# A change to a kernel

A Trainium2 kernel in raw Bass. Each change is traced through the code before it is run; then its result is given, and at the end why.

## The inputs

From the reference program:

~~~python
kernel_name = 'mk_recurrent_d2_jaxref_r8_34a7ce'
~~~

The reference program's inputs, by name, type and shape:

~~~text
L0_attn_x: float32 [4, 1024, 128]
L0_attn_k1: float32 [16, 128]
L0_attn_k2: float32 [16, 128]
L0_attn_k3: float32 [16, 128]
L0_attn_a1: float32 [16, 64, 1]
L0_attn_a2: float32 [16, 64, 1]
L0_attn_b1: float32 [16, 64, 1]
L0_attn_b2: float32 [16, 64, 1]
L0_attn_c: float32 [16, 64, 1]
L0_attn_value_weight: float32 [16, 128, 64]
L0_attn_output_weight: float32 [16, 128, 64]
L0_ffn_norm_w: float32 [128]
L0_ffn_w_macro: float32 [4, 128]
L0_ffn_w_micro: float32 [4, 2, 128]
L0_ffn_w1: float32 [8, 256, 128]
L0_ffn_w2: float32 [8, 128, 256]
L1_attn_rby: float32 [3]
L1_attn_Wq: float32 [128, 128]
L1_attn_bq: float32 [128]
L1_attn_Wk: float32 [128, 128]
L1_attn_bk: float32 [128]
L1_attn_Wv: float32 [128, 128]
L1_attn_bv: float32 [128]
L1_attn_Wo: float32 [128, 128]
L1_attn_bo: float32 [128]
L1_attn_ln_gamma: float32 [128]
L1_attn_ln_beta: float32 [128]
L1_ffn_wqkv: float32 [2, 128, 1536]
L1_ffn_q_scale: float32 [2, 64]
L1_ffn_k_scale: float32 [2, 64]
L1_ffn_wo: float32 [2, 512, 128]
L1_ffn_ln_g: float32 [2, 128]
L1_ffn_ln_b: float32 [2, 128]
L1_ffn_w1: float32 [2, 128, 682]
L1_ffn_b1: float32 [2, 682]
L1_ffn_w2: float32 [2, 341, 128]
L1_ffn_b2: float32 [2, 128]
~~~

## The kernel

This version passes the check below. Parts that the changes do not touch are left out, as marked.

~~~python
from contextlib import ExitStack
import numpy as np
import concourse.bass as bass
from concourse import mybir
from concourse.alu_op_type import AluOpType as ALU
ACT = mybir.ActivationFunctionType
F32 = mybir.dt.float32
BF16 = mybir.dt.bfloat16
I32 = mybir.dt.int32
AX = mybir.AxisListType.X
B, N, W = 4, 1024, 128
P = 128
T = N // P
HALF = 512
H0, A0 = 16, 64
NPOS = 64
HA = H0 * A0
CH = HA // P
E, F = 8, 256
NG, EPG = 4, 2
LOOPS = 2
FC = E * F // P
H1, DK = 16, 8
GH, NGRP = 4, 4
TERMS = 9
KM = 96
MROW = 96
HL, DL, WIN = 8, 64, 64
INNER = HL * DL
HID = W * 4 * 2 // 3
DEPTH = 2
HC = [(c, min(P, HID - c)) for c in range(0, HID, P)]
KEYS = WIN + P
TWO_PI = 2.0 * np.pi
MAGIC = 1.5 * 2.0 ** 23
RSQRT_SEED = float(0x5F3759DF)
PM = 0.1 * float(np.sin(2.0 * np.pi * 0.25))
EPS_ADAPTIVE = 0.1 * float(np.sin(2.0 * np.pi * 0.5))
ENGINES = 4
def build(nc, d, out):
    with ExitStack() as ctx:
        def sb(name, shape, dt=F32):
            return ctx.enter_context(nc.sbuf_tensor(name, shape, dt))
        def sem(name):
            return ctx.enter_context(nc.semaphore(name))
        PS = ctx.enter_context(nc.psum_tensor("PS", [P, 8, HALF], F32))
        def pair(i):
            return PS[:, i:i + 2, :].rearrange("p a n -> p (a n)")
        res = {}
# ... lines 50 to 82 left out
        def take(shape, dt=F32, at=None):
            n = int(np.prod(shape))
            words = n if dt == F32 else (n + 1) // 2
            if at is None:
                at = used[0]
                used[0] += words
            assert at + words <= 22528, (shape, at, words)
            v = arena[:, at:at + words]
            if dt == BF16:
                v = v.bitcast(BF16)
            names = " ".join(f"d{i}" for i in range(len(shape)))
            return v.rearrange(f"p ({names}) -> p {names}", **{f"d{i}": s for i, s in enumerate(shape)})
# ... lines 95 to 128 left out
        sw = take([T])
        um = take([T, NG])
        ue = take([T, NG])
        first = take([T, NG])
        comb = take([T, NG, EPG])
        used[0] = 0
        QS = take([2, GH, N], BF16)
        KS = take([2, GH, N], BF16)
        vaug = take([T, H1, 32])
        pb_at = used[0]
        pb = take([8, N])
        at = pb_at
        qkf = take([2, N], F32, at); at += 2 * N
        qkr = take([2, N], F32, at); at += 2 * N
        qk3 = take([2, 3, N], BF16, at)
        on = tmp[:].rearrange("p t w -> p (t w)")
        den_t = tmp2[:].rearrange("p t w -> p (t w)")
        o_t = xT[:]
        mxp = take([2, GH, T, 2])
        mneg = take([2, GH * T])
        mrs = take([2, P])
        msp = take([2, 3, P], BF16)
        used[0] = 0
        kz = take([HL, WIN + N])
        qT = take([4, N])
        vl = take([T, INNER])
        ssq = take([4, 2 * HL])
        rq = take([4, 2 * HL])
        rqt = take([4, 2 * HL])
        ml = take([2, 4])
        sl = take([3, 4])
        rl = take([3, 4])
        after = used[0]
        pl = take([3, WIN + 4 * KEYS])
        ptA = take([2, 4, P])
        ptB = take([2, 4, P])
        olT = x_in[:].rearrange("p (q c) n -> p q c n", c=4)
# ... lines 166 to 169 left out
        qk_sq = part[2:4]
        used[0] = HL * (WIN + N)
        gl = take([2, N])
        hg = take([3, N])
        names = """x_loaded xn_tile xnT_ps xnT lg clipped ex rs den_ps ab v_ps cv u cum_ps csb t1 o oT_ps oT s_ps s
        xr xrT_ps xrT rt rt_read rt_in rt_ex up_ps hs y ym z g0 x1 xn2
        xa xaT_ps xaT q_ps k_ps v1_ps qkf bf1 r1 bf2 bf3 vaug scr_w scr_done qs_loaded mx_ps mx mneg mT_ps msp m_scr m_row
        st_ps p pv on on_moved otn op_ps x2 s1
        sh_ps hcp_v hcp_a hT_ps hT qkv_ps sq rotb rqe qkr kq_ps kq vl s_lps ml p_exp pn ssq rq0 rot padded pt_ps pt o_lps ol olT_ps olT ol_ps xf
        ffn_tile f_ps g_ps a_ps gl hg y2_ps xb gfin obuf out_done
        cleared dve_step act_step pool_step arrive""".split()
        S = {n: sem(n) for n in names}
        go = sem("go")
        S0 = {n: sem(n) for n in "w_loaded k_loaded dve0 pool0 act0 u_ready sn p_ps p_read2".split()}
        def stepper(eng, s):
            n = [0]
            def link(ins):
                n[0] += 1
                ins.then_inc(s, 1)
                eng.wait_ge(s, n[0])
            return link
        def bc(v, shape, axis):
            return v.unsqueeze(axis).broadcast_to(shape)
        def meet(eng, b):
            eng.drain().then_inc(S["arrive"], 1)
            eng.wait_ge(go, b + 1)
        block = ctx.enter_context(nc.Block())
        @block.sync
        def _(sp):
            for name, _, _ in RESIDENT:
                sp.dma_start(res[name][:], d[name]).then_inc(S0["w_loaded"], 16)
            sp.dma_start(nrow, d["nrow"]).then_inc(S0["k_loaded"], 16)
            sp.dma_start(rot_src, d["rot_src"]).then_inc(S0["k_loaded"], 16)
            sp.dma_start(band_f, d["band"]).then_inc(S0["k_loaded"], 16)
            scr_qk, scr_m = d["scr_qk"], d["scr_m"]
            with sp.Fori(0, B) as b:
                xb_ = d["x"][bass.ds(b, 1)].rearrange("a (t p) w -> p (a t) w", p=P)
                ob_ = out[bass.ds(b, 1)].rearrange("a (t p) w -> p (a t) w", p=P)
                sp.dma_start(x_in[:], xb_).then_inc(S["x_loaded"], 16)
                for qk in range(2):
                    for i in range(3):
                        sp.wait_ge(S["bf%d" % (i + 1)], qk + 1)
                        sp.dma_start(scr_qk[qk, i], qk3[:, qk, i, :]).then_inc(S["scr_w"], 16)
                sp.wait_ge(S["scr_w"], 96)
                def load_group(g):
                    if g >= 2:
                        sp.wait_ge(S["on"], g - 1)
                    for qk, dst in ((0, QS), (1, KS)):
                        for i in range(3):
                            for j in range(3):
                                part = i if qk == 0 else j
                                src = scr_qk[qk, part].rearrange("(h c) n -> c h n", c=DK)
                                row = DK * (3 * i + j)
                                sp.dma_start(dst[row:row + DK, g % 2], src[:, GH * g:GH * g + GH])\
                                    .then_inc(S["qs_loaded"], 16)
                def load_max(g):
                    sp.wait_ge(S["msp"], g + 1)
                    sp.dma_start(scr_m[g % 2].rearrange("i (r c) -> r i c", c=P), msp[0:GH * T, g % 2])\
                        .then_inc(S["m_scr"], 16)
                    sp.wait_ge(S["m_scr"], 16 * (g + 1))
                    sp.dma_start(QS[MROW:MROW + 3, g % 2], scr_m[g % 2].rearrange("i (h n) -> i h n", n=N))\
                        .then_inc(S["m_row"], 16)
                def move_out(g):
                    sp.wait_ge(S["on"], g + 1)
                    for j in range(GH):
                        h = GH * g + j
                        sp.dma_start(o_t[DK * h:DK * h + DK], on[32 * j:32 * j + DK]).then_inc(S["on_moved"], 16)
                        sp.dma_start(den_t[DK * h:DK * h + DK], on[32 * j + DK:32 * j + 2 * DK])\
                            .then_inc(S["on_moved"], 16)
# ... lines 239 to 256 left out
        def _(pool):
            with pool.Fori(0, B) as b:
# ... lines 259 to 269 left out
                pool.wait_ge(S["x1"], 1)
                pool.memset(QS[64:P], 0.0).then_inc(S["cleared"], 1)
                pool.wait_ge(S["cleared"], 1)
                pool.memset(KS[64:96], 0.0).then_inc(S["cleared"], 1)
                pool.wait_ge(S["cleared"], 2)
                pool.memset(KS[96:P], 1.0).then_inc(S["cleared"], 1)
                pool.wait_ge(S["cleared"], 3)
                pool.memset(vaug[:, :, :, DK:32], 1.0).then_inc(S["cleared"], 1)
# ... lines 278 to 281 left out
                for l in range(DEPTH):
                    for t in range(T + 2):
# ... lines 284 to 288 left out
                        if t >= 2:
                            k = u - 2
                            pool.wait_ge(S["rot"], k + 1)
                            pool.wait_ge(S["rqe"], k + 1)
                            v = qk_a[k % 4].rearrange("p (h c) -> p h c", c=DL)
                            pool.tensor_tensor(v, v, bc(rq[:, k % 4], [P, 2 * HL, DL], 2), ALU.mult)\
# ... lines 295 to 305 left out
        def _(act):
            act.wait_ge(S0["dve0"], 1)
            for i in range(2):
                for c in range(CH):
                    n = i * CH + c
                    act.wait_ge(S0["u_ready"], n + 1)
                    if n >= 2:
                        act.wait_ge(S0["p_ps"], n - 1)
                    act.activation(sinb[:, n % 2], u_a[:, n % 2], ACT.Sin, scale=6.283185).then_inc(S0["sn"], 1)
            act.wait_ge(S0["u_ready"], 2 * CH + 1)
            act.activation(pe_tok.rearrange("p t (f s) -> p t f s", s=2)[:, :, :, 0], ang, ACT.Sin)\
# ... lines 317 to 319 left out
            act.wait_ge(S0["p_read2"], 1)
            act.activation(p2e[:], p2s, ACT.Exp).then_inc(S0["act0"], 1)
            act.wait_ge(S0["act0"], 3)
            with act.Fori(0, B) as b:
                link = stepper(act, S["act_step"])
                for i in range(2):
                    act.wait_ge(S["xnT_ps"], 4 * i + 4)
                    act.copy(xT[:, i * HALF:i * HALF + HALF], PS[:, 6 + i, :]).then_inc(S["xnT"], 1)
                act.wait_ge(S["clipped"], 1)
                act.activation(ex, cl, ACT.Exp).then_inc(S["ex"], 1)
                for t in range(T):
                    act.wait_ge(S["cum_ps"], t + 1)
# ... lines 332 to 343 left out
                for l in range(LOOPS):
                    for i in range(2):
                        act.wait_ge(S["xrT_ps"], 8 * l + 4 * i + 4)
                        act.activation(xT[:, i * HALF:i * HALF + HALF], PS[:, i, :], ACT.Identity,
                                       scale=res["norm_w"][:, 0:1]).then_inc(S["xrT"], 1)
                    act.wait_ge(S["rt_in"], l + 1)
                    act.activation(re, re, ACT.Exp).then_inc(S["rt_ex"], 1)
                    for c in range(FC):
                        n = l * FC + c
# ... lines 353 to 358 left out
                for i in range(2):
                    act.wait_ge(S["xaT_ps"], 4 * i + 4)
                    act.copy(xT[:, i * HALF:i * HALF + HALF], PS[:, i, :]).then_inc(S["xaT"], 1)
                for qk in range(2):
                    act.wait_ge(S["q_ps" if qk == 0 else "k_ps"], 1)
                    if qk == 0:
                        act.activation(qkf[:, 0], pair(2), ACT.Identity, bias=bqc, scale=cq).then_inc(S["qkf"], 1)
                    else:
                        act.activation(qkf[:, 1], pair(4), ACT.Identity, bias=res["bk"][:, 0:1]).then_inc(S["qkf"], 1)
                for qk in range(2):
                    act.wait_ge(S["qkf"], qk + 1)
                    act.copy(qk3[:, qk, 0], qkf[:, qk]).then_inc(S["bf1"], 1)
                for qk in range(2):
                    act.wait_ge(S["r1"], qk + 1)
                    act.copy(qk3[:, qk, 1], qkr[:, qk]).then_inc(S["bf2"], 1)
                act.wait_ge(S["scr_w"], 96)
                for g in range(NGRP):
                    for kt in range(T):
                        for j in range(GH):
                            n = (g * T + kt) * GH + j
                            act.wait_ge(S["st_ps"], n + 1)
                            if n >= 8:
                                act.wait_ge(S["pv"], n // GH - 1)
                            act.activation(pb[:, n % 8], pair(2 * (n % 2)), ACT.Exp).then_inc(S["p"], 1)
                    act.wait_ge(S["pv"], (g + 1) * T)
                    if g:
# ... lines 385 to 387 left out
                for l in range(DEPTH):
                    src = xn2 if l == 0 else xf
                    if l:
                        act.wait_ge(S["xf"], 2 * T * l)
                    act.copy(tmp[:, :, 0:64], src[:, :, 0:64]).then_inc(S["hcp_a"], 1)
                    for i in range(2):
                        act.wait_ge(S["hT_ps"], 16 * l + 4 * i + 4)
                        act.copy(xT[:, i * HALF:i * HALF + HALF], PS[:, 1 + i, :]).then_inc(S["hT"], 1)
                    if l == 0:
                        act.wait_ge(S["cleared"], 5)
                    for t in range(T + 3):
                        u = l * T + t
                        if t < T:
                            act.wait_ge(S["rotb"], u + 1)
                            if u >= 2:
                                act.wait_ge(S["ssq"], u - 1)
                            act.activation(qk_sq[u % 2], pair(2 * (t % 2)), ACT.Square).then_inc(S["sq"], 1)
                            act.copy(vl[:, t], PS[:, 4 + t % 2, :]).then_inc(S["vl"], 1)
                        if 1 <= t <= T:
                            k = (u - 1) % 4
                            act.wait_ge(S["ssq"], u)
                            act.activation(rqt[:, k], ssq[:, k], ACT.Ln).then_inc(S["act_step"], 1)
                            act.wait_ge(S["act_step"], u)
                            act.activation(rq[:, k], rqt[:, k], ACT.Exp, scale=-0.5).then_inc(S["rq0"], 1)
                        if t >= 3:
                            k, tt = u - 3, t - 3
                            act.wait_ge(S["kq_ps"], 2 * k + 1)
                            act.copy(qT[:, :, P * tt:P * tt + P], PS[:, 6, :].rearrange("p (c n) -> p c n", c=4))\
                                .then_inc(S["kq"], 1)
                            act.wait_ge(S["kq_ps"], 2 * k + 2)
                            for r in range(2):
                                act.copy(kz.rearrange("p (c r) n -> p r c n", r=2)[64 * r:64 * r + 64, r, :,
                                                                                   WIN + P * tt:WIN + P * tt + P],
                                         PS[64 * r:64 * r + 64, 7, :].rearrange("p (c n) -> p c n", c=4))\
                                    .then_inc(S["kq"], 1)
                    act.wait_ge(S["padded"], 2 * (l + 1))
                    for u in range(2 * T + 4):
                        n = 2 * T * l + u
                        if u >= 5 and u % 2 == 1:
                            q = (n - 5) // 2
                            act.wait_ge(S["o_lps"], n - 3)
                            if q >= 2:
# ... lines 430 to 432 left out
                        if u < 2 * T:
# ... lines 434 to 436 left out
                            for k in range(4):
                                act.activation(pl[:, n % 3, WIN + KEYS * k:WIN + KEYS * (k + 1)],
                                               PS[:, 2 * (n % 2) + k // 2, KEYS * (k % 2):KEYS * (k % 2) + KEYS],
                                               ACT.Exp, bias=ml[:, n % 2, k:k + 1],
                                               accum_out=sl[:, n % 3, k:k + 1]).then_inc(S["p_exp"], 1)
                        if 2 <= u <= 2 * T + 1:
# ... lines 443 to 453 left out
                    for i in range(2):
                        act.wait_ge(S["hT_ps"], 16 * l + 8 + 4 * i + 4)
                        act.activation(xT[:, i * HALF:i * HALF + HALF], PS[:, 1 + i, :], ACT.Identity,
                                       bias=res["ln_b"][:, l:l + 1], scale=res["ln_g"][:, l:l + 1])\
                            .then_inc(S["hT"], 1)
# ... lines 459 to 469 left out
        def _(dve):
# ... lines 471 to 475 left out
            def link(ins):
                k0[0] += 1
                ins.then_inc(S0["dve0"], 1)
                dve.wait_ge(S0["dve0"], k0[0])
# ... lines 480 to 495 left out
            link(dve.tensor_scalar(res["pe_base"][:], res["pe_base"][:], sc[:, 5:6], None, ALU.mult))
            link(dve.reciprocal(res["pe_base"][:], res["pe_base"][:]))
            link(dve.tensor_tensor(ang, bc(res["pos"][:], [P, T, W // 2], 2), bc(res["pe_base"][:], [P, T, W // 2], 1),
                                   ALU.mult))
# ... lines 500 to 502 left out
            link(dve.scalar_tensor_tensor(ang, ang_k, -(TWO_PI - 6.28125), ang, ALU.mult, ALU.add))
            link(dve.tensor_scalar(ang, ang, 3.1415925, -3.1415925, ALU.min, ALU.max))
            link(dve.tensor_scalar(ang_k, ang, -1.0, None, ALU.mult))
            link(dve.tensor_tensor(ang_k, ang_k, ang, ALU.min))
            dve.tensor_scalar(ang_k, ang_k, float(np.pi / 2), None, ALU.add).then_inc(S0["u_ready"], 1)
            link(dve.tensor_scalar(sc[:, 6:7], rby[:, 0:1], 0.1, 1.0, ALU.mult, ALU.add))
            link(dve.tensor_scalar(sc[:, 7:8], rby[:, 1:2], 0.05, None, ALU.mult))
            link(dve.tensor_tensor(sc[:, 8:9], sc[:, 6:7], sc[:, 7:8], ALU.add))
            link(dve.tensor_scalar(sc[:, 9:10], rby[:, 2:3], 0.15, None, ALU.mult))
            link(dve.tensor_tensor(sc[:, 8:9], sc[:, 8:9], sc[:, 9:10], ALU.add))
            link(dve.tensor_scalar(cq, sc[:, 8:9], 1.0 / float(np.sqrt(DK)), None, ALU.mult))
            link(dve.tensor_scalar(bqc, res["bq"][:, 0:1], cq, None, ALU.mult))
            link(dve.tensor_scalar(ofac, rby[:, 2:3], EPS_ADAPTIVE, 1.0, ALU.mult, ALU.add))
            link(dve.tensor_scalar(epsr, rby[:, 1:2], 0.1, 1.0, ALU.mult, ALU.add))
            link(dve.tensor_scalar(epsr, epsr, 1e-5, None, ALU.mult))
            link(dve.tensor_scalar(sc[:, 10:11], rby[:, 2:3], 0.05, None, ALU.mult))
            link(dve.tensor_tensor(sc[:, 10:11], sc[:, 10:11], sc[:, 6:7], ALU.add))
            link(dve.tensor_scalar(gam[:], res["ln_gamma"][:], sc[:, 10:11], None, ALU.mult))
            for l in range(DEPTH):
                for qk in range(2):
                    link(dve.tensor_tensor(rot_c[:, l, :, qk], rot_src[:, :, 2 * qk],
                                           bc(res["qk_scale"][:, l, qk, 0], [P, T, DL], 1), ALU.mult))
                    link(dve.tensor_tensor(rot_s[:, l, :, qk], rot_src[:, :, 2 * qk + 1],
                                           bc(res["qk_scale"][:, l, qk, 1], [P, T, DL], 1), ALU.mult))
            dve.wait_ge(S0["p_ps"], 2 * CH)
            link(dve.tensor_copy(p1.rearrange("p t h -> p (t h)"), PS[:, 0, 0:T * H0]))
            dve.tensor_scalar(p2s.rearrange("p t h -> p (t h)"), PS[:, 1, 0:T * H0], 20.0, -20.0, ALU.min, ALU.max)\
                .then_inc(S0["p_read2"], 1)
            dve.wait_ge(S0["act0"], 3)
            with dve.Fori(0, B) as b:
                link = stepper(dve, S["dve_step"])
                def rsqrt(v, y, t_, steps=3):
                    link(dve.tensor_scalar(t_.bitcast(I32), v.bitcast(I32), 1, None, ALU.logical_shift_right))
                    link(dve.tensor_scalar(y.bitcast(I32), t_.bitcast(I32), -1.0, RSQRT_SEED, ALU.mult, ALU.add))
                    for _ in range(steps):
                        link(dve.scalar_tensor_tensor(t_, y, -0.5, y, ALU.mult, ALU.mult))
                        link(dve.tensor_tensor(t_, t_, v, ALU.mult))
                        link(dve.scalar_tensor_tensor(y, t_, 1.5, y, ALU.add, ALU.mult))
                def layer_norm(src, dst, eps, done):
# ... lines 542 to 557 left out
                link(dve.tensor_tensor(cl[:, :, 0:16], lg[:, :, 0:16], p1[:], ALU.add))
                link(dve.tensor_scalar(cl[:, :, 16:48], lg[:, :, 16:48], 20.0, -20.0, ALU.min, ALU.max))
                dve.tensor_scalar(cl[:, :, 0:16], cl[:, :, 0:16], 20.0, -20.0, ALU.min, ALU.max)\
                    .then_inc(S["clipped"], 1)
                dve.wait_ge(S["ex"], 1)
# ... lines 563 to 577 left out
                def heads(v):
                    return v.rearrange("p (h a) -> p h a", a=A0)
# ... lines 580 to 596 left out
                for l in range(LOOPS):
# ... lines 598 to 630 left out
                    link(dve.tensor_tensor(cmp2, cmp2, bc(res["before"][:], sq4, 1), ALU.mult))
                    link(dve.tensor_tensor(cmp1, cmp1, cmp2, ALU.add))
                    link(dve.tensor_reduce(rank, cmp1, AX, ALU.add))
                    link(dve.tensor_scalar(rank, rank, 2.0, None, ALU.is_lt))
                    link(dve.tensor_tensor(selw, pmac, rank, ALU.mult))
                    link(dve.tensor_reduce(sw, selw, AX, ALU.add))
                    link(dve.tensor_scalar(sw, sw, 1e-9, None, ALU.add))
                    link(dve.reciprocal(sw, sw))
                    link(dve.tensor_tensor(selw, selw, bc(sw, [P, T, NG], 2), ALU.mult))
                    link(dve.tensor_reduce(um, pmic, AX, ALU.max))
                    link(dve.tensor_scalar(ue, um, 1e-9, None, ALU.add))
                    link(dve.reciprocal(ue, ue))
                    link(dve.tensor_tensor(um, um, ue, ALU.mult))
                    link(dve.tensor_tensor(selw, selw, um, ALU.mult))
# ... lines 645 to 658 left out
                dve.wait_ge(S["x1"], 1)
                layer_norm(x1, xn2, 1e-5, "xn2")
                dve.wait_ge(S["xn2"], T)
                dve.tensor_tensor(xa[:], xn2[:], pe_tok[:], ALU.add).then_inc(S["xa"], 1)
                for qk in range(2):
                    dve.wait_ge(S["bf1"], qk + 1)
                    dve.tensor_tensor(qkr[:, qk], qkf[:, qk], qk3[:, qk, 0], ALU.subtract).then_inc(S["r1"], 1)
                for i in range(2):
                    dve.wait_ge(S["v1_ps"], 1)
                    dve.wait_ge(S["cleared"], 4)
                    dve.tensor_tensor(vaug[:, 4 * i:4 * i + 4, :, 0:DK],
                                      PS[:, 6 + i, :].rearrange("p (t h c) -> p t h c", t=4, c=DK),
                                      bc(res["bv"].rearrange("p (h c) -> p h c", c=DK), [P, 4, H1, DK], 1), ALU.add)\
                        .then_inc(S["vaug"], 1)
                for qk in range(2):
                    dve.wait_ge(S["bf2"], qk + 1)
                    dve.tensor_tensor(qk3[:, qk, 2], qkr[:, qk], qk3[:, qk, 1], ALU.subtract).then_inc(S["bf3"], 1)
                for g in range(NGRP):
                    for n in range(GH * T * 2):
                        j, t, hf = n // (2 * T), n // 2 % T, n % 2
                        dve.wait_ge(S["mx_ps"], g * 64 + n + 1)
                        dve.tensor_reduce(mxp[:, g % 2, j, t, hf:hf + 1], PS[:, 6 + n % 2, :], AX, ALU.max)\
                            .then_inc(S["mx"], 1)
                    dve.wait_ge(S["mx"], (g + 1) * 64)
                    link(dve.tensor_reduce(mneg[:, g % 2], mxp[:, g % 2].rearrange("p j t f -> p (j t) f"),
                                           AX, ALU.max))
                    dve.tensor_scalar(mneg[:, g % 2], mneg[:, g % 2], -1.0, None, ALU.mult).then_inc(S["mneg"], 1)
                    dve.wait_ge(S["mT_ps"], g + 1)
                    if g >= 2:
                        dve.wait_ge(S["m_scr"], 16 * (g - 1))
                    rows = slice(0, GH * T)
                    link(dve.tensor_copy(mrs[rows, 0], PS[rows, 6, 0:P]))
                    link(dve.tensor_copy(msp[rows, g % 2, 0], mrs[rows, 0]))
                    link(dve.tensor_tensor(mrs[rows, 1], mrs[rows, 0], msp[rows, g % 2, 0], ALU.subtract))
                    link(dve.tensor_copy(msp[rows, g % 2, 1], mrs[rows, 1]))
                    dve.tensor_tensor(msp[rows, g % 2, 2], mrs[rows, 1], msp[rows, g % 2, 1], ALU.subtract)\
                        .then_inc(S["msp"], 1)
                dve.wait_ge(S["msp"], NGRP)
                dve.wait_ge(S["on_moved"], 128 * NGRP)
                link(dve.reciprocal(den_t, den_t))
                dve.scalar_tensor_tensor(o_t, o_t, ofac, den_t, ALU.mult, ALU.mult).then_inc(S["otn"], 1)
                dve.wait_ge(S["op_ps"], 1)
                link(dve.tensor_tensor(tmp.rearrange("p t w -> p (t w)"), pair(0), xa.rearrange("p t w -> p (t w)"),
                                       ALU.add))
                link(dve.tensor_tensor(tmp[:], tmp[:], bc(res["bo"][:], [P, T, W], 1), ALU.add))
# ... lines 704 to 708 left out
                for l in range(DEPTH):
                    xs = xn2 if l == 0 else xf
                    dve.wait_ge(S["sh_ps"], 2 * l + 1)
                    dve.tensor_copy(tmp[:, :, 64:W], PS[:, 0, :].rearrange("p (t c) -> p t c", c=64))\
                        .then_inc(S["hcp_v"], 1)
                    def rotate(t):
# ... lines 715 to 720 left out
                        qk_ps = pair(2 * (t % 2))
                        shape = [P, 2, HL, DL]
                        dve.tensor_tensor(qk_a[u % 4].rearrange("p (q h c) -> p q h c", q=2, c=DL),
                                          qk_ps.rearrange("p (q h c) -> p q h c", q=2, c=DL),
                                          bc(rot_c[:, l, t], shape, 2), ALU.mult)
                        for hf in range(2):
                            o = qk_b[u % 2].rearrange("p (q h f c) -> p q h f c", q=2, h=HL, f=2)[:, :, :, hf]
                            v = qk_ps.rearrange("p (q h f c) -> p q h f c", q=2, h=HL, f=2)[:, :, :, 1 - hf]
                            w = rot_s[:, l, t].rearrange("p q (f c) -> p q f c", f=2)[:, :, hf]
                            ins = dve.tensor_tensor(o, v, bc(w, [P, 2, HL, DL // 2], 2), ALU.mult)
                        ins.then_inc(S["rotb"], 1)
                    for t in range(T + 2):
                        u = l * T + t
                        if t < T:
                            rotate(t)
                        if 1 <= t <= T:
                            k = (u - 1) % 4
                            dve.wait_ge(S["sq"], u)
                            link(dve.tensor_reduce(ssq[:, k], qk_sq[(u - 1) % 2].rearrange("p (h c) -> p h c", c=DL),
                                                   AX, ALU.add))
                            dve.tensor_scalar(ssq[:, k], ssq[:, k], 1e-24, None, ALU.max).then_inc(S["ssq"], 1)
                        if t >= 2:
                            k = (u - 2) % 4
                            y, v, w = rq[:, k], ssq[:, k], rqt[:, k]
                            dve.wait_ge(S["rq0"], u - 1)
                            link(dve.scalar_tensor_tensor(w, y, -0.5, y, ALU.mult, ALU.mult))
                            link(dve.tensor_tensor(w, w, v, ALU.mult))
                            link(dve.scalar_tensor_tensor(y, w, 1.5, y, ALU.add, ALU.mult))
                            dve.tensor_scalar(rq[:, k, 0:HL], rq[:, k, 0:HL], 8.0, None, ALU.mult)\
                                .then_inc(S["rqe"], 1)
                    for u in range(2 * T + 5):
                        n = 2 * T * l + u
                        if u < 2 * T:
                            sv = PS[:, 2 * (n % 2):2 * (n % 2) + 2, 0:2 * KEYS].rearrange("p a (h c) -> p a h c", h=2)
                            dve.wait_ge(S["s_lps"], n + 1)
                            if n >= 2:
                                dve.wait_ge(S["p_exp"], 4 * (n - 1))
                            link(dve.tensor_reduce(ml[:, n % 2].rearrange("p (a h) -> p a h", a=2), sv, AX, ALU.max))
                            dve.tensor_scalar(ml[:, n % 2], ml[:, n % 2], -1.0, None, ALU.mult).then_inc(S["ml"], 1)
                        if 1 <= u <= 2 * T:
                            m = n - 1
                            dve.wait_ge(S["p_exp"], 4 * (m + 1))
                            link(dve.reciprocal(rl[:, m % 3], sl[:, m % 3]))
                            v = pl[:, m % 3, WIN:WIN + 4 * KEYS].rearrange("p (h c) -> p h c", c=KEYS)
                            dve.tensor_tensor(v, v, bc(rl[:, m % 3], [P, 4, KEYS], 2), ALU.mult).then_inc(S["pn"], 1)
                        if u >= 6 and u % 2 == 0:
                            t = (u - 6) // 2
                            dve.wait_ge(S["ol_ps"], l * T + t + 1)
# ... lines 769 to 783 left out
                    for i in range(2):
                        dve.wait_ge(S["y2_ps"], 2 * l + i + 1)
                        v = tmp2[:, 4 * i:4 * i + 4].rearrange("p t w -> p (t w)")
                        o = xf[:, 4 * i:4 * i + 4].rearrange("p t w -> p (t w)")
                        dve.tensor_tensor(o, v, PS[:, 7 if i == 0 else 0, :], ALU.add).then_inc(S["xf"], T // 2)
                    dve.wait_ge(S["xf"], 2 * T * (l + 1))
                dve.wait_ge(S["gfin"], 1)
# ... lines 791 to 794 left out
        def _(pe):
            def mm(o, w, v, start=True, stop=True, **kw):
                return pe.matmul(o, w, v, start=start, stop=stop, **kw)
            pe.wait_ge(S0["w_loaded"], 16 * len(RESIDENT))
# ... lines 799 to 806 left out
            pe.wait_ge(S0["p_read2"], 1)
            def transposes(src, bank, ready, done, base=0):
                for t in range(T):
                    if ready:
                        pe.wait_ge(S[ready], base + t + 1)
                    pe.transpose(PS[:, bank + t // 4, P * (t % 4):P * (t % 4) + P], src[:, t], ident[:])\
                        .then_inc(S[done], 1)
            with pe.Fori(0, B) as b:
# ... lines 815 to 819 left out
                def values(t):
                    if t >= 2:
                        pe.wait_ge(S["u"], t - 1)
                    for hf in range(2):
                        ins = mm(PS[:, 2 * (t % 2) + hf, :], xT[:, P * t:P * t + P],
                                 res["vw"][:, HALF * hf:HALF * hf + HALF])
                    ins.then_inc(S["v_ps"], 1)
# ... lines 827 to 829 left out
                mm(PS[:, 5, 0:T * H0], upper[:], ex[:, :, 0:16], stop=False)
                mm(PS[:, 5, 0:T * H0], ones[:], rsum, start=False).then_inc(S["den_ps"], 1)
                for t in range(T):
                    pe.wait_ge(S["cv"], t + 1)
# ... lines 834 to 848 left out
                def out_transposes(t):
                    pe.wait_ge(S["o"], t + 1)
                    if t == 1:
                        pe.wait_ge(S["u"], T)
                    if t >= 2:
                        pe.wait_ge(S["oT"], t - 1)
                    for c in range(CH):
                        ins = pe.transpose(PS[:, 2 * (t % 2) + c // 4, P * (c % 4):P * (c % 4) + P],
                                           o_all[:, t, P * c:P * c + P], ident[:])
                    ins.then_inc(S["oT_ps"], 1)
# ... lines 859 to 868 left out
                for l in range(LOOPS):
# ... lines 870 to 874 left out
                    def up(c):
                        n = l * FC + c
                        if n >= 2:
                            pe.wait_ge(S["hs"], n - 1)
                        if c == 1:
                            pe.wait_ge(S["rt_read"], l + 1)
                        for i in range(2):
                            ins = mm(PS[:, 2 * (c % 2) + i, :], res["w1e"][:, P * c:P * c + P],
                                     xT[:, HALF * i:HALF * i + HALF])
                        ins.then_inc(S["up_ps"], 1)
                    def down(e):
                        n = l * E + e
                        pe.wait_ge(S["hs"], 2 * n + 2)
                        if n >= 2:
                            pe.wait_ge(S["ym"], n - 1)
                        else:
                            pe.wait_ge(S["s"], T)
                        for t in range(T):
                            for i in range(2):
                                c = 2 * e + i
                                ins = mm(PS[:, 4 + 2 * (e % 2) + t // 4, W * (t % 4):W * (t % 4) + W],
                                         hs[:, c % 4, P * t:P * t + P], res["w2e"][:, c], start=(i == 0), stop=(i == 1))
                        ins.then_inc(S["y"], 1)
# ... lines 898 to 902 left out
                            up(2 * e + 3)
                        down(e)
                pe.wait_ge(S["xa"], 1)
                transposes(xa, 0, None, "xaT_ps")
                pe.wait_ge(S["xaT"], 2)
                for i in range(2):
                    ins = mm(PS[:, 2 + i, :], res["wq"][:], xT[:, HALF * i:HALF * i + HALF])
                ins.then_inc(S["q_ps"], 1)
                for i in range(2):
                    ins = mm(PS[:, 4 + i, :], res["wk"][:], xT[:, HALF * i:HALF * i + HALF])
                ins.then_inc(S["k_ps"], 1)
                for t in range(T):
                    ins = mm(PS[:, 6 + t // 4, W * (t % 4):W * (t % 4) + W], xT[:, P * t:P * t + P], res["wv"][:])
                ins.then_inc(S["v1_ps"], 1)
                pe.wait_ge(S["vaug"], 2)
                pe.wait_ge(S["qkf"], 2)
                def maxima(g, lo, hi):
                    for n in range(lo, hi):
                        j, t, hf = n // (2 * T), n // 2 % T, n % 2
                        if n == 0:
                            pe.wait_ge(S["qs_loaded"], 16 * 18 * (g + 1))
                        if g * 64 + n >= 2:
                            pe.wait_ge(S["mx"], g * 64 + n - 1)
                        if n == 0 and g:
                            pe.wait_ge(S["msp"], g)
                        mm(PS[:, 6 + n % 2, :], QS[0:KM, g % 2, j, P * t:P * t + P],
                           KS[0:KM, g % 2, j, HALF * hf:HALF * hf + HALF]).then_inc(S["mx_ps"], 1)
                    if hi == 64:
                        pe.wait_ge(S["mneg"], g + 1)
                        pe.transpose(PS[0:GH * T, 6, 0:P], mneg[:, g % 2], ident[:]).then_inc(S["mT_ps"], 1)
                maxima(0, 0, 64)
                for g in range(NGRP):
                    pe.wait_ge(S["m_row"], 16 * (g + 1))
                    for kt in range(T + 1):
                        for j in range(GH):
                            if kt < T:
                                n = (g * T + kt) * GH + j
                                if n >= 2:
                                    pe.wait_ge(S["p"], n - 1)
                                for i in range(2):
                                    ins = mm(PS[:, 2 * (n % 2) + i, :], KS[:, g % 2, j, P * kt:P * kt + P],
                                             QS[:, g % 2, j, HALF * i:HALF * i + HALF])
                                ins.then_inc(S["st_ps"], 1)
                                if g + 1 < NGRP:
                                    maxima(g + 1, 8 * kt + 2 * j, 8 * kt + 2 * j + 2)
                            if kt >= 1 and j % 2 == 1:
                                k = kt - 1
                                i = j // 2
                                if i == 0:
                                    pe.wait_ge(S["p"], (g * T + k + 1) * GH)
                                if k == 0 and g:
                                    pe.wait_ge(S["on"], g)
                                for h in range(GH):
                                    n = (g * T + k) * GH + h
                                    ins = mm(PS[32 * h:32 * h + 32, 4 + i, :], vaug[:, k, GH * g + h],
                                             pb[:, n % 8, HALF * i:HALF * i + HALF], start=(k == 0), stop=(k == T - 1),
                                             tile_position=(0, 32 * h))
                                if i == 1:
                                    ins.then_inc(S["pv"], 1)
                pe.wait_ge(S["otn"], 1)
                pe.wait_ge(S["p"], NGRP * T * GH)
                for t in range(T):
                    ins = mm(PS[:, t // 4, W * (t % 4):W * (t % 4) + W], o_t[:, P * t:P * t + P], res["wo1"][:])
                ins.then_inc(S["op_ps"], 1)
                pe.wait_ge(S["s1"], 1)
                for l in range(DEPTH):
                    xs = xn2 if l == 0 else xf
                    def shifted(src):
                        for t in range(T):
                            o = PS[:, 0, 64 * t:64 * t + 64]
                            ins = mm(o, shift[:], src[:, t, 64:W], stop=(t == 0))
                            if t:
                                ins = mm(o, shift_in[:], src[:, t - 1, 64:W], start=False)
                        ins.then_inc(S["sh_ps"], 1)
                    if l:
# ... lines 978 to 983 left out
                    def qkv(t):
                        u = l * T + t
                        if t >= 2:
                            pe.wait_ge(S["vl"], u - 1)
                        w = res["wqkv"][:, l]
                        for i, bank in enumerate((2 * (t % 2), 2 * (t % 2) + 1, 4 + t % 2)):
                            ins = mm(PS[:, bank, :], xT[:, P * t:P * t + P], w[:, HALF * i:HALF * i + HALF])
                        ins.then_inc(S["qkv_ps"], 1)
                    def kq(t):
                        u = l * T + t
                        pe.wait_ge(S["qkr"], u + 1)
                        for i in range(2):
                            if u:
                                pe.wait_ge(S["kq"], 3 * u - 2 + 2 * i)
                            for c in range(4):
                                ins = pe.transpose(PS[:, 6 + i, P * c:P * c + P],
                                                   qk_a[u % 4][:, HALF * i + P * c:HALF * i + P * c + P], ident[:])
                            ins.then_inc(S["kq_ps"], 1)
# ... lines 1002 to 1083 left out
RESIDENT = [
# ... lines 1085 to 1096 left out
def constants():
# ... lines 1098 to 1109 left out
    band = np.tile(np.stack([seen & (k >= WIN), seen], 1), 2)
# ... lines 1111 to 1132 left out
    def rows(v):
        return np.broadcast_to(np.asarray(v)[None], (P,) + np.asarray(v).shape).copy()
    def chunks(v, n):
        return np.ascontiguousarray(v.reshape((n, P) + v.shape[1:]).swapaxes(0, 1))
# ... lines 1137 to 1174 left out
def kernel(**inputs):
# ... lines 1176 to 1179 left out
    for name, v in {**constants(), **layouts(inputs)}.items():
        arrays[f"in_{name}"] = v
        d[name] = nc.dram_tensor(f"in_{name}", v.shape, mybir.dt.from_np(v.dtype), kind="ExternalInput").ap()
    d["scr_qk"] = nc.dram_tensor("scr_qk", (2, 3, P, N), BF16, kind="Internal").ap()
    d["scr_m"] = nc.dram_tensor("scr_m", (2, 3, GH * N), BF16, kind="Internal").ap()
    out = nc.dram_tensor("out_x", (B, N, W), F32, kind="ExternalOutput").ap()
# ... lines 1186 to 1189 left out
~~~

## The check

Each version is built for the chip and then run in the instruction-level simulator with its race detector on. The run must end, and the outputs must be finite and agree with the reference within bounds. A version can fail by a data race, a semaphore race, a deadlock, NaN or inf, wrong values, a read of memory that it has not written, or a refusal by the build. The simulator fills memory that was never written with NaN and refuses most reads of bytes that still belong to an earlier tile.

## Change 1, to the kernel above

~~~diff
--- before.py
+++ after.py
@@ -188,6 +188,8 @@
                 ins.then_inc(s, 1)
                 eng.wait_ge(s, n[0])
             return link
+        def max_bank(g, n):
+            return n % 8 if g == 0 else 6 + n % 2
         def bc(v, shape, axis):
             return v.unsqueeze(axis).broadcast_to(shape)
         def meet(eng, b):
@@ -406,9 +408,7 @@
                         if 1 <= t <= T:
                             k = (u - 1) % 4
                             act.wait_ge(S["ssq"], u)
-                            act.activation(rqt[:, k], ssq[:, k], ACT.Ln).then_inc(S["act_step"], 1)
-                            act.wait_ge(S["act_step"], u)
-                            act.activation(rq[:, k], rqt[:, k], ACT.Exp, scale=-0.5).then_inc(S["rq0"], 1)
+                            act.activation(rqt[:, k], ssq[:, k], ACT.Sqrt).then_inc(S["rq0"], 1)
                         if t >= 3:
                             k, tt = u - 3, t - 3
                             act.wait_ge(S["kq_ps"], 2 * k + 1)
@@ -520,6 +520,8 @@
             link(dve.tensor_scalar(gam[:], res["ln_gamma"][:], sc[:, 10:11], None, ALU.mult))
             for l in range(DEPTH):
                 for qk in range(2):
+                    if qk == 0:
+                        link(dve.tensor_scalar(res["qk_scale"][:, l, 0], res["qk_scale"][:, l, 0], 8.0, None, ALU.mult))
                     link(dve.tensor_tensor(rot_c[:, l, :, qk], rot_src[:, :, 2 * qk],
                                            bc(res["qk_scale"][:, l, qk, 0], [P, T, DL], 1), ALU.mult))
                     link(dve.tensor_tensor(rot_s[:, l, :, qk], rot_src[:, :, 2 * qk + 1],
@@ -677,7 +679,7 @@
                     for n in range(GH * T * 2):
                         j, t, hf = n // (2 * T), n // 2 % T, n % 2
                         dve.wait_ge(S["mx_ps"], g * 64 + n + 1)
-                        dve.tensor_reduce(mxp[:, g % 2, j, t, hf:hf + 1], PS[:, 6 + n % 2, :], AX, ALU.max)\
+                        dve.tensor_reduce(mxp[:, g % 2, j, t, hf:hf + 1], PS[:, max_bank(g, n), :], AX, ALU.max)\
                             .then_inc(S["mx"], 1)
                     dve.wait_ge(S["mx"], (g + 1) * 64)
                     link(dve.tensor_reduce(mneg[:, g % 2], mxp[:, g % 2].rearrange("p j t f -> p (j t) f"),
@@ -743,11 +745,10 @@
                             k = (u - 2) % 4
                             y, v, w = rq[:, k], ssq[:, k], rqt[:, k]
                             dve.wait_ge(S["rq0"], u - 1)
+                            link(dve.reciprocal(y, w))
                             link(dve.scalar_tensor_tensor(w, y, -0.5, y, ALU.mult, ALU.mult))
                             link(dve.tensor_tensor(w, w, v, ALU.mult))
-                            link(dve.scalar_tensor_tensor(y, w, 1.5, y, ALU.add, ALU.mult))
-                            dve.tensor_scalar(rq[:, k, 0:HL], rq[:, k, 0:HL], 8.0, None, ALU.mult)\
-                                .then_inc(S["rqe"], 1)
+                            dve.scalar_tensor_tensor(y, w, 1.5, y, ALU.add, ALU.mult).then_inc(S["rqe"], 1)
                     for u in range(2 * T + 5):
                         n = 2 * T * l + u
                         if u < 2 * T:
@@ -921,13 +922,15 @@
                         j, t, hf = n // (2 * T), n // 2 % T, n % 2
                         if n == 0:
                             pe.wait_ge(S["qs_loaded"], 16 * 18 * (g + 1))
-                        if g * 64 + n >= 2:
-                            pe.wait_ge(S["mx"], g * 64 + n - 1)
+                        if n >= (2 if g else 8):
+                            pe.wait_ge(S["mx"], g * 64 + n - (1 if g else 7))
                         if n == 0 and g:
                             pe.wait_ge(S["msp"], g)
-                        mm(PS[:, 6 + n % 2, :], QS[0:KM, g % 2, j, P * t:P * t + P],
+                        mm(PS[:, max_bank(g, n), :], QS[0:KM, g % 2, j, P * t:P * t + P],
                            KS[0:KM, g % 2, j, HALF * hf:HALF * hf + HALF]).then_inc(S["mx_ps"], 1)
                     if hi == 64:
+                        if g == 0:
+                            pe.wait_ge(S["mx"], 64)
                         pe.wait_ge(S["mneg"], g + 1)
                         pe.transpose(PS[0:GH * T, 6, 0:P], mneg[:, g % 2], ident[:]).then_inc(S["mT_ps"], 1)
                 maxima(0, 0, 64)
@@ -935,6 +938,8 @@
                     pe.wait_ge(S["m_row"], 16 * (g + 1))
                     for kt in range(T + 1):
                         for j in range(GH):
+                            if kt < T and g + 1 < NGRP:
+                                maxima(g + 1, 8 * kt + 2 * j, 8 * kt + 2 * j + 1)
                             if kt < T:
                                 n = (g * T + kt) * GH + j
                                 if n >= 2:
@@ -944,7 +949,7 @@
                                              QS[:, g % 2, j, HALF * i:HALF * i + HALF])
                                 ins.then_inc(S["st_ps"], 1)
                                 if g + 1 < NGRP:
-                                    maxima(g + 1, 8 * kt + 2 * j, 8 * kt + 2 * j + 2)
+                                    maxima(g + 1, 8 * kt + 2 * j + 1, 8 * kt + 2 * j + 2)
                             if kt >= 1 and j % 2 == 1:
                                 k = kt - 1
                                 i = j // 2
~~~

### Trace

**Step 1. Inventory, in diff order.**
- `max_bank(g, n)` is a build-time helper: bank `n % 8` for group 0, `6 + n % 2` otherwise.
- ACT: `Ln`, its `act_step` pair and `Exp` become one `Sqrt` from `ssq[:, k]` into `rqt[:, k]`, incrementing `rq0`.
- DVE setup: `res["qk_scale"][:, l, 0]` is multiplied by 8 in place, once per `l`.
- DVE maxima: the reduce reads `max_bank(g, n)`.
- DVE Newton: a linked `reciprocal(y, w)` is added, the 8.0 scaling of `rq` goes, and the last `scalar_tensor_tensor` increments `rqe`.
- PE `maxima`: new `mx` waits, new banks, and `mx >= 64` before group 0's transpose.
- PE group loop: each pair of maxima is split around the `st` matmuls.

**Step 2. Are all eight banks free when group 0 starts?** The last users of banks 0 and 1 are the `xaT_ps` transposes, read by ACT; PE passed `pe.wait_ge(S["xaT"], 2)`. Banks 2 to 5 hold q and k, read by the `qkf` activations. Banks 6 and 7 hold v, read by DVE for `vaug`. PE executes `pe.wait_ge(S["vaug"], 2)` and `pe.wait_ge(S["qkf"], 2)` before `maxima(0, 0, 64)`. Every previous reader is closed by those three waits.

**Step 3. Reuse inside group 0.** Trips n=0..7 write banks 0..7 with no `mx` wait. At n=8, bank 0, the wait is `mx >= 1`, which is the reduce of n=0. At n=40, bank 0, it is `mx >= 33`, the reduce of n=32. At n=63, bank 7, it is `mx >= 56`, the reduce of n=55. DVE waits `mx_ps >= n + 1` and reads the same `n % 8`. The Trainium skill's PSUM page says two engines on one bank and quadrant at once raise a collision; here PE and DVE are always on different banks.

**Step 4. From group 0 to its successors.** The transpose into bank 6 follows `mx >= 64` and `mneg >= 1`, so reads of n=54 and n=62 are over. The first `st` matmuls write banks 0 to 3 and `pv` writes 4 and 5; the same `mx >= 64` precedes both in PE order, and every group 0 reduce has then completed. The new wait does not block: all 64 matmuls were already issued, and DVE needs nothing else from PE to reduce them.

**Step 5. Groups 1 to 3.** The old n=0 and n=1 waits on `mx` are gone; what protects banks 6 and 7? For n=0, `pe.wait_ge(S["msp"], g)` remains. DVE increments `msp` after `mx >= 64 * g` and after copying `PS[rows, 6, 0:P]`, so both the transpose read and the last reduces are done. n=1 on bank 7 follows in PE order. At n=2 the wait is `mx >= 64*g + 1`, which is n=0 of that group; at n=63 it is `64*g + 62`, the reduce of n=61, same bank 7. The counts are exact.

**Step 6. Can moving a maximum before `st` deadlock?** At g=0, kt=0, j=0 the call is `maxima(1, 0, 1)`, needing `qs_loaded >= 576` and `msp >= 1`. PE has passed `m_row >= 16`, which SP sends only after `msp >= 1`. `load_group(1)` has no `on` wait. For g=1, group 2's load needs `on >= 1`, which depends on group 0's `pv`, finished at kt=8 of the previous trip. SP's call order is left out. However, the former code met the same `qs_loaded` wait after only the first `st` of group g; a single `st` cannot yield `on` for that group, so SP's listed waits gain no new dependency. Later, n=1 of the pair waits only for `msp`-ordered state, and n=2 waits for n=0's reduce, which needs only DVE. `st` still waits `p >= n - 1`; ACT's `pv >= n // GH - 1` at n=8 needs `pv` 1, issued at kt=1, j=3 after `st` n=7, as the loop still does.

**Step 7. Does the split cover each maximum once?** kt=0, j=0 gives 0 and 1; kt=4, j=1 gives 34 and 35; kt=7, j=3 gives 62 and 63. Only the call with `hi` 64 transposes. Banks 6 and 7 are disjoint from `st` and `pv`.

**Step 8. The inverse root's arithmetic.** `w` is sqrt(v), y is 1/w, then w = -0.5·y², w·v, and y·(1.5 + w): one Newton step for 1/sqrt(v). The clamp 1e-24 gives w=1e-12 and y=1e12, with y² 1e24, finite in fp32. Every dependent pair is linked; the last result reaches Pool through `rqe`.

**Step 9. Is the factor 8 preserved, and applied once?** `rq[:, k, 0:HL]` served the q half, and `qk_a` is laid out `(q h c)` with q first. Slice `[:, l, 0]` holds both the cosine and sine scale for qk=0, so both `rot_c` and `rot_s` gain 8. `ssq` comes from `Square` of the raw PSUM pair, unaffected. The setup precedes `dve.Fori`, so a batch trip does not repeat it, and each `l` scales its own slice before reading it. The link orders the write against both reads.

**Step 10. New writers of `rq` and `rqt`.** DVE now writes `rq` for index i in trip i+2; has Pool finished reading index i-4 in that slot? DVE waits `rq0 >= i + 1`. ACT issues that increment in trip i+1, after trip i waited for `kq_ps` of index i-3, which PE reaches after `qkr` for that index. That count includes index i-4; the `qkr` increment on Pool is in left-out lines, but it was the chain protecting ACT's former write to `rq`. For `rqt`, ACT writes index i after `ssq >= i + 1`; DVE's last use for i-4 was in trip i-2, three trips before that increment at trip i+1. The Trainium skill's PSUM page calls the VectorE queue strict FIFO, and the intervening reduces are linked. At l=1, DVE u=10 waits `rq0 >= 9`, matching ACT's u=9.

**Step 11. Removed `act_step` increments.** The old waits counted 1 to 16 directly, which leaves no room for another increment among them. `dve_step` keeps three links per trip. Extra `dve0` links: ACT's printed wait is only 1, and later setup is gated by `p_read2`, issued after them. Any use of `act_step` in left-out lines cannot be judged.

**Step 12. Forecast.** No fault stands. The riskiest new access is `st` and `pv` writing banks 0 to 5 after group 0's maxima, closed by `pe.wait_ge(S["mx"], 64)`; next is DVE's write of `rq`, closed through `rq0`. The version should pass, with residual doubt in the omitted lines.

Verdict before the run: it passes the check (chance of passing: 90 in 100).

### Result

The version passed the check.

## Why change 1 passed

A near version was refused by the build:

~~~text
AssertionError: tensor_tensor_reduce: (op0=max, op1=max) has no custom-DVE op; supported combos are [('add', 'add'), ('add', 'max'), ('add', 'min'), ('mult', 'add'), ('mult', 'max'), ('subtract', 'max')]
  line 1196, in kernel: build(nc, d, out)
  line 470, in build: @block.vector
  line 686, in _: dve.tensor_tensor_reduce(mjunk[:, m % 2], PS[:, bank, :], PS[:, bank + 1, :], 1.0, -3e38,
~~~

From that version to this one (the hunks that bear on the fault; 2 others are left out):

~~~diff
--- before.py
+++ after.py
@@ -145,6 +145,5 @@
         den_t = tmp2[:].rearrange("p t w -> p (t w)")
         o_t = xT[:]
-        mxp = take([2, GH, T])
-        mjunk = take([2, HALF])
+        mxp = take([2, GH, T, 2])
         mneg = take([2, GH * T])
         mrs = take([2, P])
@@ -191,5 +190,5 @@
             return link
         def max_bank(g, n):
-            return 2 * (n % 4) if g == 0 else 6
+            return n % 8 if g == 0 else 6 + n % 2
         def bc(v, shape, axis):
             return v.unsqueeze(axis).broadcast_to(shape)
@@ -678,16 +677,13 @@
                     dve.tensor_tensor(qk3[:, qk, 2], qkr[:, qk], qk3[:, qk, 1], ALU.subtract).then_inc(S["bf3"], 1)
                 for g in range(NGRP):
-                    for n in range(GH * T):
-                        m = g * GH * T + n
-                        bank = max_bank(g, n)
-                        dve.wait_ge(S["mx_ps"], m + 1)
-                        if m >= 2:
-                            dve.wait_ge(S["mx"], m - 1)
-                        dve.tensor_tensor_reduce(mjunk[:, m % 2], PS[:, bank, :], PS[:, bank + 1, :], 1.0, -3e38,
-                                                 ALU.max, ALU.max, mxp[:, g % 2, n // T, n % T:n % T + 1])\
+                    for n in range(GH * T * 2):
+                        j, t, hf = n // (2 * T), n // 2 % T, n % 2
+                        dve.wait_ge(S["mx_ps"], g * 64 + n + 1)
+                        dve.tensor_reduce(mxp[:, g % 2, j, t, hf:hf + 1], PS[:, max_bank(g, n), :], AX, ALU.max)\
                             .then_inc(S["mx"], 1)
-                    dve.wait_ge(S["mx"], (g + 1) * GH * T)
-                    dve.tensor_scalar(mneg[:, g % 2], mxp[:, g % 2].rearrange("p j t -> p (j t)"), -1.0, None,
-                                      ALU.mult).then_inc(S["mneg"], 1)
+                    dve.wait_ge(S["mx"], (g + 1) * 64)
+                    link(dve.tensor_reduce(mneg[:, g % 2], mxp[:, g % 2].rearrange("p j t f -> p (j t) f"),
+                                           AX, ALU.max))
+                    dve.tensor_scalar(mneg[:, g % 2], mneg[:, g % 2], -1.0, None, ALU.mult).then_inc(S["mneg"], 1)
                     dve.wait_ge(S["mT_ps"], g + 1)
                     if g >= 2:
@@ -924,22 +920,19 @@
                 def maxima(g, lo, hi):
                     for n in range(lo, hi):
-                        j, t = n // T, n % T
-                        m = g * GH * T + n
+                        j, t, hf = n // (2 * T), n // 2 % T, n % 2
                         if n == 0:
                             pe.wait_ge(S["qs_loaded"], 16 * 18 * (g + 1))
-                        if g == 0 and n >= 4:
-                            pe.wait_ge(S["mx"], n - 3)
-                        if g:
-                            pe.wait_ge(S["mx"], m)
+                        if n >= (2 if g else 8):
+                            pe.wait_ge(S["mx"], g * 64 + n - (1 if g else 7))
                         if n == 0 and g:
                             pe.wait_ge(S["msp"], g)
-                        for hf in range(2):
-                            ins = mm(PS[:, max_bank(g, n) + hf, :], QS[0:KM, g % 2, j, P * t:P * t + P],
-                                     KS[0:KM, g % 2, j, HALF * hf:HALF * hf + HALF])
-                        ins.then_inc(S["mx_ps"], 1)
-                    if hi == GH * T:
+                        mm(PS[:, max_bank(g, n), :], QS[0:KM, g % 2, j, P * t:P * t + P],
+                           KS[0:KM, g % 2, j, HALF * hf:HALF * hf + HALF]).then_inc(S["mx_ps"], 1)
+                    if hi == 64:
+                        if g == 0:
+                            pe.wait_ge(S["mx"], 64)
                         pe.wait_ge(S["mneg"], g + 1)
                         pe.transpose(PS[0:GH * T, 6, 0:P], mneg[:, g % 2], ident[:]).then_inc(S["mT_ps"], 1)
-                maxima(0, 0, GH * T)
+                maxima(0, 0, 64)
                 for g in range(NGRP):
                     pe.wait_ge(S["m_row"], 16 * (g + 1))
~~~

The rule that decides the near version comes from its message: `tensor_tensor_reduce` with `op0=max, op1=max` "has no custom-DVE op", so the build stopped at `dve.tensor_tensor_reduce(mjunk[:, m % 2], PS[:, bank, :], PS[:, bank + 1, :], 1.0, -3e38,`. This version instead reduces one bank per instruction with `dve.tensor_reduce(mxp[:, g % 2, j, t, hf:hf + 1], PS[:, max_bank(g, n), :], AX, ALU.max)`. It stores both halves in `mxp = take([2, GH, T, 2])` and merges them with a second linked reduce. The refused form also gave VectorE two PSUM tensors; the Trainium skill's PSUM page says the second reads as zeros. That was not run.

The timing risk is bank reuse. In group 0, `pe.wait_ge(S["mx"], g * 64 + n - (1 if g else 7))` asks for 1 at n=8 and 56 at n=63, the reduce eight earlier on the same bank. In later groups it asks for the reduce two earlier. Their n=0 and n=1 rest on `pe.wait_ge(S["msp"], g)`, and group 0's handover of banks 0 to 5 rests on `pe.wait_ge(S["mx"], 64)`. These orders come from the code; the near run never reached them.

On a chip. No chip run of this version is shown, and a pass in the simulator leaves that open.

The trace in hindsight. The forecast was right. Steps 3 to 5 decided it: the waits 1, 33, 56, 64g+1 and 64g+62 recount correctly. Step 11 is false where it says "`dve_step` keeps three links per trip": the Newton block has three, but a trip with t from 2 to 8 also links the `ssq` reduce, four in all. The total is unchanged, so the conclusion stands. No step asked whether the reduce instruction is one the builder accepts, which is what the near version failed. Step 6 rested on SP's unprinted call order, step 10 on unprinted `qkr` lines, and step 11 on unprinted `act_step` uses; the pass settles those doubts for the simulator only.

To carry over. When a maximum over several PSUM banks is restructured, check that the builder supports the exact op pair and that VectorE takes at most one tensor input from PSUM. Then recount each bank's reuse wait, including the first trips of each later group.
